# A change to a kernel

A Trainium2 kernel in raw Bass. Each change is traced through the code before it is run; then its result is given, and at the end why.

## The inputs

From the reference program:

~~~python
kernel_name = 'mk_hybrid_d1_jaxref_r4_aa5c6a'
~~~

The reference program's inputs, by name, type and shape:

~~~text
L0_attn_a_x: float32 [4, 1024, 256]
L0_attn_a_M_init: float32 [256, 256]
L0_attn_a_eta_w: float32 [256]
L0_attn_a_eta_b: float32 [1]
L0_attn_a_alpha_w: float32 [256]
L0_attn_a_alpha_b: float32 [1]
L0_attn_a_gate_w: float32 [256]
L0_attn_a_gate_b: float32 [1]
L0_attn_a_vg_w1: float32 [256, 256]
L0_attn_a_vg_w2: float32 [256, 256]
L0_attn_b_Wqkv: float32 [768, 256]
L0_attn_b_bqkv: float32 [768]
L0_attn_b_Wo: float32 [256, 256]
L0_attn_b_bo: float32 [256]
L0_ffn_gate_w: float32 [8, 256]
L0_ffn_w_gate: float32 [8, 256, 352]
L0_ffn_w_up: float32 [8, 256, 352]
L0_ffn_w_down: float32 [8, 352, 256]
L0_ffn_sw_gate: float32 [256, 352]
L0_ffn_sw_up: float32 [256, 352]
L0_ffn_sw_down: float32 [352, 256]
L0_ffn_shared_gate_w: float32 [1, 256]
~~~

## The kernel

This version passes the check below. Parts that the changes do not touch are left out, as marked.

~~~python
import concourse.bass as bass
from concourse import mybir
from contextlib import ExitStack
F32 = mybir.dt.float32
I32 = mybir.dt.int32
U32 = mybir.dt.uint32
BF16 = mybir.dt.bfloat16
ALU = mybir.AluOpType
ACT = mybir.ActivationFunctionType
AX = mybir.AxisListType
P = 128
B, S, D = 4, 1024, 256
TOKENS = B * S
NT = TOKENS // P
KD = D // P
E, TOPK, I = 8, 2, 352
SHARED = E
IP = -(-I // P) * P
KI = IP // P
NBT = (TOKENS * TOPK) // P + E
NB = NBT - 1
XW = D + 16
SRC = 6
AHEAD = 4
LOOK = 8
BESIDE = (TOKENS // P - LOOK) // LOOK
NA = LOOK + 16
PIECE = 8
GU = 2 * I
NS = NT + NB
EPS = 1e-5
def new_semaphore(nc, sems, name):
    sems.append(nc.alloc_semaphore(name))
    return sems[-1]
# ... lines 35 to 41 stand in the diff
    with ctx:
        sb = lambda n, s, d=F32: ctx.enter_context(nc.sbuf_tensor(f"{tag}_{n}", s, d))
# ... lines 44 to 53 stand in the diff
        yb = [row() for u in range(2)]
        mv = sb("mv", [P, NT, 2])
        rstd = sb("rstd", [P, NT])
        eps = sb("eps", [P, 1])
        lg = sb("lg", [P, NT, E + 1])
        EX = NT - LOOK
        extra_T = [row().rearrange("p (k t) -> p k t", k=KD) for u in range(2)]
# ... lines 61 to 63 left out
        iotab = sb("iotab", [1, NBT])
        one256 = sb("one256", [P, NT * E])
        choices = lambda: row().rearrange("p (t e) -> p t e", e=E)
        eq = choices()
        pk = [choices() for k in range(TOPK)]
        mx = [sb(f"mx{k}", [P, NT]) for k in range(TOPK)]
# ... lines 70 to 72 left out
        cw = sb("cw", [P, NT, XW - D])
        pick = sb("pick", [P, NBT, TOPK]); y_weight = sb("y_weight", [P, NBT])
        sg = sb("sg", [P, NT])
# ... lines 76 to 84 left out
        base = sb("base", [P, E])
        CH = TOPK * NT
        pos = sb("pos", [P, CH], I32); part_i = sb("part_i", [P, CH], I32)
        pos_p = sb("pos_p", [P, CH], BF16); pos_j = sb("pos_j", [P, CH], BF16)
        posf = sb("posf", [P, CH])
# ... lines 90 to 100 stand in the diff
        bexi = sb("bexi", [1, NBT], I32)
        ps = [ctx.enter_context(nc.psum_tensor(f"{tag}_ps{i}", [P, 512], F32)) for i in range(8)]
        psT, psH, psG, psU, psD = ps[0], ps[1], ps[2:4], ps[4:6], ps[6]
        psL = ps[7]
        psR = (ps[7][:, 0:NT * E], ps[7][:, NT * E:2 * NT * E])
        psI = ps[7][:, 0:2 * NBT]
# ... lines 107 to 110 left out
        bex_done = sem("bex_done"); slots_ready = sem("slots_ready"); inv_ready = sem("inv_ready"); inv_done = sem("inv_done")
        xn_stored = [sem(f"xn_stored{u}") for u in range(SRC)]
        due = sem("due")
        src_ready = sem("src_ready")
        src_loaded = [sem(f"src_loaded{u}") for u in range(SRC)]
        T_done = sem("T_done"); srcT_ready = sem("srcT_ready")
        g_done = sem("g_done"); u_done = sem("u_done"); silu_done = sem("silu_done")
        hid_ready = sem("hid_ready"); hT_done = sem("hT_done"); hidT_ready = sem("hidT_ready")
# ... lines 119 to 129 stand in the diff
        runs = []
        n = 0
        while n < NS:
            k, width = kind(n), UNROLL[kind(n)]
            like = n
            while NA <= n < LAST and like + 2 < NS and kind(n - 3) == kind(like + 2) == k:
                like += 1
            times = (like - n) // width
# ... lines 138 to 177 stand in the diff
                           allow_small_or_imprecise_dtypes=True)
            nc.gpsimd.iota(iotab[:, :], [[1, NBT]], base=0, channel_multiplier=0,
                           allow_small_or_imprecise_dtypes=True)
            nc.gpsimd.memset(one256[:, :], 1.0)
            nc.gpsimd.memset(upper[:, :], 1.0).then_inc(ones_set, 1)
            pool.wait_ge(ones_set, 1)
            nc.gpsimd.affine_select(out=upper[:, :], in_=upper[:, :], compare_op=ALU.is_gt, fill=0.0,
                                    base=0, pattern=[[1, P]], channel_multiplier=-1).then_inc(consts_done, 1)
            nc.gpsimd.iota(iota_p[:, :], [[1, P]], base=0, channel_multiplier=0, allow_small_or_imprecise_dtypes=True)
# ... lines 187 to 193 stand in the diff
                if j >= SRC:
                    pool.wait_ge(y_sent[u], j // SRC * 16)
                    pool.sem_inc(due, 1)
                nc.gpsimd.indirect_dma_start(
                    out=src[u][:, :], out_offset=None, in_=xn_d,
                    in_offset=bass.IndirectOffsetOnAxis(ap=slots_i[:, j, 0:1].bitcast(U32), axis=0)
# ... lines 200 to 213 stand in the diff
            pool.wait_ge(cw_stored, 16)
            for j in range(AHEAD):
                if j < 2:
                    pool.wait_ge(T_done, NA - 1 + j)
                fetch(j)
            for j in range(NB):
# ... lines 220 to 230 stand in the diff
            act.wait_ge(var_done, 1)
            nc.scalar.activation(rstd[:, :], mv[:, :, 1], ACT.Sqrt, bias=eps[:, :]).then_inc(std_done, 1)
            nc.scalar.preload_act_table(ACT.Silu)
# ... lines 234 to 239 left out
            def gates_out():
                act.wait_ge(lg_ready, 1)
                nc.scalar.activation(half_gate[:, LOOK:], lg[:, LOOK:, E], ACT.Tanh, scale=0.5).then_inc(sg_all, 1)
            def source_out(n, u):
                act.wait_ge(T_done, n + 1)
                nc.scalar.copy(srcT[u][:, :, :].rearrange("p k t -> p (k t)"), psT[:, 0:D]).then_inc(srcT_ready, 1)
# ... lines 246 to 254 left out
            def y_out(n, s, sent=None):
                act.wait_ge(d_done, n + 1)
                if sent is not None:
                    act.wait_ge(y_sent[(s - 2) % SRC], sent)
                nc.scalar.activation(yb[s % 2][:, :], psD[:, 0:D], ACT.Copy, scale=y_weight[:, bass.ds(n - NA, 1)]).then_inc(y_ready, 1)
# ... lines 260 to 262 left out
            def step(n, n0, u, k, i=0):
                here = n0 + u
                look = k == "shared" and n < LOOK
# ... lines 266 to 269 left out
                if 0 <= here - LOOK - 6 < CH // PIECE:
                    lanes(here - LOOK - 6)
                silu_step(n, (n0 + u) % 2)
# ... lines 273 to 275 left out
                if n0 + u + 1 < NS:
                    source_out(n + 1, (n0 + u + 1) % 2)
                if look:
                    extra_out(n * BESIDE + 2)
                if here == LOOK + 1:
# ... lines 281 to 297 left out
        def _(dve):
# ... lines 299 to 311 left out
            def extra(x):
# ... lines 313 to 315 left out
                normalise(2 + x % 4, LOOK + x).then_inc(x_src, 1)
# ... lines 317 to 331 left out
            def choice_weights():
# ... lines 333 to 335 left out
                last.then_inc(cw_ready, 1)
            def choose(k):
                over_e = lambda v: v[:, :, None].to_broadcast([P, NT, E])
                index = iota8[:, None, :].to_broadcast([P, NT, E])
                at = lg[:, :, 0:E] if k == 0 else lg2[:, :, :]
# ... lines 341 to 359 left out
            def counts():
                dve.wait_ge(rank_done, 1)
                flat = lambda v: v[:, :, :].rearrange("p e t -> p (e t)")
# ... lines 363 to 376 left out
                nc.vector.tensor_tensor_scan(bend[:, :], one256[:, 0:E], nblk[:, :], 0.0, ALU.mult, ALU.add)
                dve.drain()
                nc.vector.tensor_tensor(base[:, :], bend[:, :], nblk[:, :], ALU.subtract)
                dve.drain()
                nc.vector.scalar_tensor_tensor(base[:, :], base[:, :], float(P), exc[:, :, 0], ALU.mult, ALU.subtract)
                dve.drain()
            def positions():
                nc.vector.tensor_tensor(slot[:, :, :], exc[:, :, :],
                                        base[:, :, None].to_broadcast([P, E, NT]), ALU.add)
                dve.drain()
                nc.vector.tensor_tensor(slot[:, :, :], slot[:, :, :], by_e(psR[0]), ALU.add)
                dve.drain()
                for k in range(TOPK):
                    nc.vector.tensor_tensor(eq[:, :, :], pk[k][:, :, :], slot[:, :, :].rearrange("p e t -> p t e"), ALU.mult)
                    dve.drain()
                    nc.vector.tensor_reduce(posf[:, k * NT:(k + 1) * NT], eq[:, :, :], AX.X, ALU.add)
# ... lines 393 to 401 left out
            def one_hots(i):
# ... lines 403 to 408 left out
                nc.vector.tensor_tensor(hot_j[:, :, :], iota_j[:, None, :].to_broadcast([P, PIECE, NBT]),
                                        over(pos_j, NBT), ALU.is_equal).then_inc(hot_ready, 1)
# ... lines 411 to 413 left out
                nc.vector.tensor_tensor(hot_id[i % 2][:, :, 0, :], hot_j[:, :, :], over(tile1, NBT), ALU.mult)
                dve.drain().then_inc(inv_ready, 1)
            def slots():
                dve.wait_ge(inv_done, CH // PIECE)
                of_tile, of_lane = psI[:, 0:NBT], psI[:, NBT:2 * NBT]
                nc.vector.tensor_scalar(empty[:, :], of_tile, 0.0, None, ALU.is_equal)
                nc.vector.tensor_scalar(pick[:, :, 1], of_tile, float(NT), None, ALU.is_gt)
                nc.vector.tensor_scalar(place[:, :], of_tile, -1.0, None, ALU.add)
                dve.drain()
                nc.vector.scalar_tensor_tensor(place[:, :], of_lane, float(NT), place[:, :], ALU.mult, ALU.add)
                nc.vector.tensor_scalar(pick[:, :, 0], pick[:, :, 1], -1.0, 1.0, ALU.mult, ALU.add)
# ... lines 425 to 432 stand in the diff
                dve.drain()
                nc.vector.tensor_reduce(bex[:, :], ble[:, :, :], AX.X, ALU.add)
                dve.drain()
                nc.vector.tensor_scalar(bexi[:, :], bex[:, :], float(E - 1), None, ALU.min).then_inc(bex_done, 1)
            def weight_of(n, u):
                mine = pick[:, bass.ds(n - NA, 1), :].rearrange("p a k -> p (a k)")
                nc.vector.scalar_tensor_tensor(mine, src[u][:, D:D + TOPK], 1.0, mine, ALU.mult, ALU.mult,
                                               accum_out=y_weight[:, bass.ds(n - NA, 1)])
            def hidden(n, u, routed=None):
                dve.wait_ge(u_done, n + 1)
                if routed is not None:
                    weight_of(n, routed)
                dve.wait_ge(silu_done, n + 1)
                nc.vector.tensor_tensor(hid[u][:, 0:I], silu[u][:, :], psU[u][:, 0:I], ALU.mult).then_inc(hid_ready, 1)
            def add_shared(n, u, t):
# ... lines 448 to 456 stand in the diff
                dve.wait_ge(T_done, n - 1)
                if isinstance(n, int) and 2 <= n < LOOK + 2:
                    dve.wait_ge(xn_stored[u], n // 2 * 16)
                normalise(u, t).then_inc(src_ready, 1)
            def step(n, n0, u, k, between=None):
                ahead, here = n0 + u + 2, n0 + u
                if kind(ahead) == "shared":
                    source(n + 2, here % 2, n + 2)
                if k == "shared" and n < LOOK:
                    gate_of(n)
                if k == "shared" and n < LOOK:
                    for x in range(n * BESIDE + 4, min(n * BESIDE + 4 + BESIDE, EX)):
                        extra(x)
                if here + 1 < NS:
                    hidden(n + 1, (here + 1) % 2, buffer(here + 1, 0, "routed") if kind(here + 1) == "routed" else None)
                if between is not None:
                    between()
                if k == "shared":
# ... lines 475 to 481 left out
            finding = {LOOK: choose_first, LOOK + 1: lambda: choose(1), LOOK + 2: counts, LOOK + 3: positions,
                       FOUND - 1: block_experts, FOUND: slots}
            for n in range(NA):
                i = n - LOOK - 4
                if i == 0:
                    choice_weights()
                step(n, n, 0, "shared", finding.get(n, (lambda: one_hots(i)) if 0 <= i < CH // PIECE else None))
            for n0, times, k in runs:
                if k == "routed":
                    if times:
                        with dve.Fori(0, times) as i:
                            for u in range(UNROLL[k]):
# ... lines 494 to 520 stand in the diff
                for k in range(KD):
                    last = nc.tensor.transpose(bank[:, k * P:(k + 1) * P], src[u][:, k * P:(k + 1) * P], ident[:, :])
                return last
            def extra_in(x):
# ... lines 525 to 531 left out
            def extra_logits(x):
                pe.wait_ge(x_srcT, x + 1)
                for k in range(KD):
                    last = nc.tensor.matmul(psL[:, x * (E + 1):(x + 1) * (E + 1)], extra_T[x % 2][:, k, :],
                                            W["gate_up"][:, k, (E + 1) * GU:], start=(k == 0), stop=(k == KD - 1))
                if x == EX - 1:
                    last.then_inc(l_lg, 1)
            def ranks():
                pe.wait_ge(chosen, 2)
                flat = both[:, :, :].rearrange("p t e -> p (t e)")
                nc.tensor.matmul(psR[0], upper[:, :], flat, start=True, stop=True)
                nc.tensor.matmul(psR[1], ones[:, :], flat, start=True, stop=True).then_inc(rank_done, 1)
# ... lines 544 to 547 left out
                    last = nc.tensor.matmul(psI, hot_p[i % 2][:, c, :], hot_id[i % 2][:, c, :, :].rearrange("p a j -> p (a j)"),
                                            start=(i == 0 and c == 0), stop=(i == CH // PIECE - 1 and c == PIECE - 1))
                last.then_inc(inv_done, 1)
            def rows_in(n, b, k, loaded):
# ... lines 552 to 558 stand in the diff
                    pe.wait_ge(srcT_ready, n)
                if isinstance(n, int) and 0 < n <= LOOK:
                    pe.wait_ge(x_srcT, (n - 1) * BESIDE + 2)
                transpose_rows(psT, b).then_inc(T_done, 1)
            def gate_up(n, u, e):
                pe.wait_ge(srcT_ready, n + 1)
                if not (isinstance(n, int) and n < 2):
                    pe.wait_ge(hid_ready, n - 1)
                if isinstance(n, int) and 2 <= n < LOOK + 2:
                    pe.wait_ge(sg_done, n - 1)
                shared = isinstance(e, int) and e == SHARED
                look = isinstance(n, int) and n < LOOK
                for half, (bank, done) in enumerate(((psG, g_done), (psU, u_done))):
                    first = I * (1 - half) if shared else I * half
                    width = I + E + 1 if look and half == 0 else I
                    for k in range(KD):
                        last = nc.tensor.matmul(bank[u][:, 0:width], srcT[u][:, k, :],
                                                W["gate_up"][:, k, bass.ds(e * GU + first, width)],
# ... lines 577 to 582 left out
            def hidden_T(n, u):
                pe.wait_ge(hid_ready, n + 1)
                if not (isinstance(n, int) and n == 0):
                    pe.wait_ge(hidT_ready, n)
                for k in range(KI):
                    last = nc.tensor.transpose(psH[:, k * P:(k + 1) * P], hid[u][:, k * P:(k + 1) * P], ident[:, :])
                last.then_inc(hT_done, 1)
            def down(n, u, e, before):
                pe.wait_ge(hidT_ready, n + 1)
                if before == "shared":
                    pe.wait_ge(d_used, n)
                elif before == "routed":
                    pe.wait_ge(y_ready, n - NA)
                elif before == "late":
                    pe.wait_ge(d_used, n - NB)
                for k in range(KI):
                    last = nc.tensor.matmul(psD[:, 0:D], hidT[u][:, k, :], W["down"][:, k, e, :],
                                            start=(k == 0), stop=(k == KI - 1))
                last.then_inc(d_done, 1)
            def expert(n, k):
                if k != "routed":
                    return SHARED
                return pe.value_load(bexi[0:1, bass.ds(n - NA, 1)], min_val=0, max_val=E - 1)
            def step(n, n0, u, k, i=0, known=None, more=False):
                here = n0 + u
                here_e, before_e = known if known is not None else (expert(n, k), None)
# ... lines 609 to 635 left out
            pe.wait_ge(weights_loaded[0], weights_loaded[1])
# ... lines 637 to 658 left out
def memory_phase(nc, tag, X, x_loaded, stats, ident, ones, work, m0T, w1T, w2T, weights_loaded, rates_w, rates_b, gate_w, gate_b, later_loads):
# ... lines 660 to 662 left out
    with ctx:
        sb = lambda n, s, d=F32: ctx.enter_context(nc.sbuf_tensor(f"{tag}_{n}", s, d))
        sem = lambda n: new_semaphore(nc, sems, f"{tag}_{n}")
        xT = sb("xT", [P, KD, NC, B, XC])
        km = sb("km", [P, KD, ROWS + 2])
        flat = work[:, :, :].rearrange("p t d -> p (t d)")
# ... lines 669 to 700 left out
        ps = [ctx.enter_context(nc.psum_tensor(f"{tag}_ps{i}", [P, 512], F32)) for i in range(8)]
# ... lines 702 to 722 left out
        def _(pool):
# ... lines 724 to 733 left out
            nc.gpsimd.affine_select(out=esel[:, 0, :], in_=esel[:, 0, :], compare_op=ALU.is_equal, fill=0.0,
                                    base=0, pattern=[[0, P]], channel_multiplier=1)
            nc.gpsimd.affine_select(out=esel[:, 1, :], in_=esel[:, 1, :], compare_op=ALU.is_equal, fill=0.0,
                                    base=-1, pattern=[[0, P]], channel_multiplier=1).then_inc(consts, 1)
# ... lines 738 to 806 left out
        def _(dve):
# ... lines 808 to 857 left out
            dve.wait_ge(*weights_loaded)
# ... lines 859 to 882 left out
            nc.vector.tensor_tensor(kks[:, :], kk2[:, 0, :], kk2[:, 1, :], ALU.add).then_inc(kk_ready, 1)
            with dve.Fori(0, NC // 2) as tt:
                for u in range(2):
# ... lines 886 to 889 left out
                    nc.vector.tensor_reduce(ea[:, t, :], sig[u][:, :, 0:CHUNK], AX.X, ALU.add).then_inc(ea_ready, 1)
# ... lines 891 to 912 left out
            def step(tq, v, no_result, first=False):
# ... lines 914 to 929 left out
                for j in range(KD):
                    dve.wait_ge(h_ready, t * KD + (j + 1))
                    nc.vector.tensor_reduce(hs[:, j, :], h[q][:, j, :, c, :], AX.X, ALU.add).then_inc(hs_ready, 1)
# ... lines 933 to 943 left out
                nc.vector.tensor_tensor(prods[:, :, :], prod[:, 0, :, :], prod[:, 1, :, :], ALU.add).then_inc(prods_ready, 1)
# ... lines 945 to 977 left out
            def result(tq, v, i):
                t = pair_tile(tq, v, i)
                dve.wait_ge(f_done, tq * 8 + (v - 2) * 2 + (i + 1))
                nc.vector.tensor_tensor(X[:, t, :], X[:, t, :], psF[:, 0:D], ALU.add).then_inc(f_used, 1)
# ... lines 982 to 991 left out
        def _(pe):
# ... lines 993 to 1016 left out
            nc.tensor.matmul(psK[:, 2 * ROWS:2 * ROWS + 1], ones[:, :], m0n[:, :], start=True, stop=True).then_inc(sc_done, 1)
# ... lines 1018 to 1114 left out
HEADS, HD = 16, 16
GROUP = 4
# ... lines 1117 to 1123 left out
PART_RUNS = [(0, PARTS, 0, 0), (3, 2, 0, 1), (5, 1, 0, 2)]
# ... lines 1125 to 1128 left out
UNITS = QT * GROUP
SLOTS = 2 * QT
SHARE = UNITS // SLOTS
LEAD = 4
# ... lines 1133 to 1160 left out
def load_one(sp, a, b, g, n, qk_d, v_d):
# ... lines 1162 to 1165 left out
    row, count, q_part, k_part = PART_RUNS[i]
# ... lines 1167 to 1175 left out
        last = nc.tensor.matmul(out[j:j + 32, :], stationary[:, j:j + 32], moving, start=True, stop=True,
                                tile_position=(0, j), skip_group_check=True)
# ... lines 1178 to 1202 left out
        last = nc.tensor.matmul(bank[0:GROUP * 3, q * P:(q + 1) * P],
                                a.mx3[:, v * (QT // 2) + q, :, :].rearrange("p r c -> p (r c)"),
                                identb[:, :], start=True, stop=True)
# ... lines 1206 to 1218 left out
        sb = lambda n, s, d=F32: ctx.enter_context(nc.sbuf_tensor(f"{tag}_{n}", s, d))
        sem = lambda n: new_semaphore(nc, sems, f"{tag}_{n}")
# ... lines 1221 to 1223 left out
def qkv_phase(nc, tag, X, stats, ident, identb, wqk, wv, bqk, bv, weights_loaded, a, qk_d, v_d):
# ... lines 1225 to 1227 left out
    with ctx:
        sb = lambda n, s, d=F32: ctx.enter_context(nc.sbuf_tensor(f"{tag}_{n}", s, d))
        sem = lambda n: new_semaphore(nc, sems, f"{tag}_{n}")
# ... lines 1231 to 1237 left out
        ps = [ctx.enter_context(nc.psum_tensor(f"{tag}_ps{i}", [P, 512], F32)) for i in range(6)]
# ... lines 1239 to 1249 left out
        early = [(0, v) for v in range(UNITS)] + [(1, v) for v in range(LEAD * SHARE)]
# ... lines 1251 to 1256 left out
        def _(sp):
            for c in range(NCH):
                u = c % 2
                b, half = divmod(c, NCH // B)
                for m in range(NM):
                    sp.wait_ge(lo_ready, c * NM + m + 1)
                    for i in range(P // (HD * GROUP)):
                        rows = slice(i * HD * GROUP, (i + 1) * HD * GROUP)
                        sp.dma_start(qk_d[m // KD, b, m % KD * (NG // KD) + i, :, :, :, half * CW:(half + 1) * CW]
                                     .rearrange("s d r t -> (d r) s t"), parts[u][m][rows, :, :]).then_inc(parts_stored[u], 16)
# ... lines 1267 to 1298 left out
        def _(act):
# ... lines 1300 to 1315 left out
            act.wait_ge(*weights_loaded)
# ... lines 1317 to 1330 left out
        def _(dve):
# ... lines 1332 to 1341 left out
            def rows(c):
# ... lines 1343 to 1351 left out
            dve.wait_ge(*weights_loaded)
            for c in range(NCH):
# ... lines 1354 to 1359 left out
                for m in range(NM):
# ... lines 1361 to 1363 left out
                    nc.vector.scalar_tensor_tensor(rest[m][:, :], psQ[m % 2][:, :], bqk[:, m:m + 1],
                                                   parts[u][m][:, part_at(m, 0), :], ALU.add, ALU.subtract).then_inc(rest_ready, 1)
                    maxima(c, m)
                for j in range(CT):
                    dve.wait_ge(v_done, c * CT + j + 1)
                    nc.vector.tensor_tensor(vt[u][j][:, :, 0:HD],
                                            psV[j % 2][:, 0:D].rearrange("p (h d) -> p h d", d=HD),
                                            bv[:, :].rearrange("p (h d) -> p h d", d=HD), ALU.add).then_inc(v_ready, 1)
                    maxima(c, NM + j)
        @block.tensor
        def _(pe):
# ... lines 1375 to 1390 left out
            pe.wait_ge(*weights_loaded)
# ... lines 1392 to 1436 left out
def scores_phase(nc, tag, X, ident, identb, bo, a, qk_d, v_d, O):
# ... lines 1438 to 1440 left out
    with ctx:
        sb = lambda n, s, d=F32: ctx.enter_context(nc.sbuf_tensor(f"{tag}_{n}", s, d))
        sem = lambda n: new_semaphore(nc, sems, f"{tag}_{n}")
# ... lines 1444 to 1553 left out
        def _(pe):
# ... lines 1555 to 1569 left out
            def sums(b, g, s, part, first=False):
# ... lines 1571 to 1637 left out
def out_projection_phase(nc, tag, X, stats, ident, wo, weights_loaded, O):
# ... lines 1639 to 1641 left out
    with ctx:
        sb = lambda n, s, d=F32: ctx.enter_context(nc.sbuf_tensor(f"{tag}_{n}", s, d))
        sem = lambda n: new_semaphore(nc, sems, f"{tag}_{n}")
        o = [sb(f"o{u}", [P, D]) for u in range(4)]
        oT = [sb(f"oT{u}", [P, KD, P]) for u in range(2)]
        psT = [ctx.enter_context(nc.psum_tensor(f"{tag}_psT{u}", [P, 512], F32)) for u in range(2)]
# ... lines 1648 to 1664 left out
        def _(dve):
            with dve.Fori(0, NT // 4) as tt:
                for u in range(4):
                    t = tt * 4 + u
                    dve.wait_ge(y_done, t + 1)
                    nc.vector.tensor_tensor(X[:, t, :], X[:, t, :], psY[u % 2][:, 0:D], ALU.add).then_inc(y_used, 1)
                    dve.wait_ge(y_used, t + 1)
                    nc.vector.bn_stats(stats[:, t, :], X[:, t, :])
        @block.tensor
        def _(pe):
            def transposes(t, u, first=False):
# ... lines 1676 to 1678 left out
                for k in range(KD):
                    last = nc.tensor.transpose(psT[u % 2][:, k * P:(k + 1) * P], o[u][:, k * P:(k + 1) * P], ident[:, :])
# ... lines 1681 to 1690 left out
            pe.wait_ge(*weights_loaded)
# ... lines 1692 to 1700 left out
def memory_moe_attention_moe_kernel(nc, x, m0T, w1T, w2T, rates_w, rates_b, gate_w, gate_b,
                                    gate_up, down_a, down_b, wqk, wv, wo, bqk, bv, bo, out):
    ctx = ExitStack()
    with ctx:
        def alloc(where, name, shape, dtype=F32):
            return where.enter_context(nc.sbuf_tensor(name, shape, dtype))
        X = alloc(ctx, "X", [P, NT, D])
        stats = alloc(ctx, "stats", [P, NT, 6])
        ident = alloc(ctx, "ident", [P, P]); identb = alloc(ctx, "identb", [P, P], BF16)
        ones = alloc(ctx, "ones", [P, P])
        work = alloc(ctx, "work", [P, NT, D])
        W = {}
# ... lines 1713 to 1719 stand in the diff
        x_loaded = [sem(f"x_loaded{q}") for q in range(B)]; memory_loaded = sem("memory_loaded"); moe_loaded = sem("moe_loaded"); experts_loaded = sem("experts_loaded")
        attention_loaded = sem("attention_loaded"); zero_ready = sem("zero_ready")
        ident_ready = sem("ident_ready"); wo_loaded = sem("wo_loaded")
        def load_down(sp, down, loaded):
# ... lines 1724 to 1726 left out
        with first_half:
# ... lines 1728 to 1731 left out
            W["down"] = alloc(first_half, "W_down1", [P, KI, E + 1, D])
            W["gate_up"] = alloc(first_half, "W_gate_up1", [P, KD, (E + 1) * GU + E + 1])
            def later_loads(sp):
                sp.dma_start(W["gate_up"][:, :, :], gate_up).then_inc(moe_loaded, 16)
                sp.wait_ge(zero_ready, 1)
                load_down(sp, W["down"], moe_loaded)
                for dst, src in ((Wqk, wqk), (Wv, wv)):
                    sp.dma_start(dst[:, :, :], src).then_inc(attention_loaded, 16)
# ... lines 1740 to 1742 left out
            with nc.Block() as block:
                @block.sync
                def _(sp):
                    for q, loaded in enumerate(x_loaded):
                        tiles = slice(q * NT // len(x_loaded), (q + 1) * NT // len(x_loaded))
                        sp.dma_start(X[:, tiles, :], x[:, tiles, :]).then_inc(loaded, 16)
                    for dst, src in ((M0, m0T), (W1, w1T), (W2, w2T), (Rw, rates_w)):
                        sp.dma_start(dst[:, :, :], src).then_inc(memory_loaded, 16)
# ... lines 1751 to 1754 left out
                def _(dve):
                    nc.vector.memset(W["down"][I % P:P, I // P, :, :], 0.0)
                    nc.vector.memset(ones[:, :], 1.0)
                    dve.drain().then_inc(zero_ready, 1)
                @block.gpsimd
                def _(pool):
                    nc.gpsimd.memset(ident[:, :], 0.0).then_inc(ident_ready, 1)
                    pool.wait_ge(ident_ready, 1)
                    nc.gpsimd.affine_select(out=ident[:, :], in_=ident[:, :], compare_op=ALU.not_equal, fill=1.0,
                                            base=0, pattern=[[-1, P]], channel_multiplier=1).then_inc(ident_ready, 1)
# ... lines 1765 to 1771 stand in the diff
        with second_half:
            W["down"] = alloc(second_half, "W_down2", [P, KI, E + 1, D])
            W["gate_up"] = alloc(second_half, "W_gate_up2", [P, KD, (E + 1) * GU + E + 1]); Wo = alloc(second_half, "Wo", [P, KD, D])
            with nc.Block() as block:
                @block.vector
                def _(dve):
                    nc.vector.memset(W["down"][I % P:P, I // P, :, :], 0.0)
                    dve.drain().then_inc(zero_ready, 1)
                @block.sync
                def _(sp):
                    sp.dma_start(Wo[:, :, :], wo).then_inc(wo_loaded, 16)
                    sp.dma_start(W["gate_up"][:, :, :], gate_up).then_inc(experts_loaded, 16)
# ... lines 1784 to 1790 stand in the diff
    from concourse.bass_utils import run_bass_kernel_spmd
    a = {name: np.asarray(v) for name, v in inputs.items()}
    mem = lambda n: a["L0_attn_a_" + n]
    att = lambda n: a["L0_attn_b_" + n]
    moe = lambda n: a["L0_ffn_" + n]
    tiles = lambda w: w.reshape(-1, P, w.shape[-1]).transpose(1, 0, 2)
    wqkv = att("Wqkv").reshape(HEADS, 3, HD, D)
    bqkv = att("bqkv").reshape(HEADS, 3, HD)
    by_group = lambda v: v.reshape(NG, GROUP, *v.shape[1:])
    experts = lambda n: np.concatenate([moe("w_" + n), moe("sw_" + n)[None]])
    routed = np.concatenate([moe("w_gate"), moe("w_up")], axis=2).transpose(1, 0, 2).reshape(D, E * GU)
    router = np.concatenate([moe("gate_w"), moe("shared_gate_w")]).T
    gate_up = np.concatenate([routed, moe("sw_up"), moe("sw_gate"), router], axis=1)
    down = experts("down")
    arrays = {
        "x": mem("x").reshape(NT, P, D).transpose(1, 0, 2),
        "m0T": tiles(mem("M_init").T), "w1T": tiles(mem("vg_w1").T), "w2T": tiles(mem("vg_w2").T),
        "rates_w": tiles(np.stack([mem("eta_w"), mem("alpha_w")], 1)),
        "rates_b": np.concatenate([mem("eta_b"), mem("alpha_b")]).reshape(2, 1),
        "gate_w": mem("gate_w").reshape(KD, P).T, "gate_b": mem("gate_b").reshape(1, 1),
        "gate_up": tiles(gate_up),
        "down_a": down[:, :I // P * P].reshape(E + 1, I // P, P, D).transpose(2, 1, 0, 3),
        "down_b": down[:, I // P * P:].transpose(1, 0, 2),
        "wqk": tiles(by_group(wqkv[:, 0:2]).transpose(4, 2, 0, 3, 1).reshape(D, 2 * D)),
        "wv": tiles(wqkv[:, 2].transpose(2, 0, 1).reshape(D, D)), "wo": tiles(att("Wo").T),
        "bqk": by_group(bqkv[:, 0:2]).transpose(2, 0, 3, 1).reshape(2 * KD, P).T,
        "bv": bqkv[:, 2].reshape(1, D), "bo": att("bo").reshape(1, D),
    }
    nc = bacc.Bacc("TRN2", target_bir_lowering=False, num_devices=1)
    feeds, args = {}, []
    for name, v in arrays.items():
# ... lines 1822 to 1828 stand in the diff
~~~

## The check

Each version is built for the chip and then run in the instruction-level simulator with its race detector on. The run must end, and the outputs must be finite and agree with the reference within bounds. A version can fail by a data race, a semaphore race, a deadlock, NaN or inf, wrong values, a read of memory that it has not written, or a refusal by the build. The simulator fills memory that was never written with NaN and refuses most reads of bytes that still belong to an earlier tile. The race detector takes semaphore waits and drains, with what follows from them, as order. Queue order serves between TensorE's matmuls and transposes, except in the row-tile case below; on another engine it does not order a compute instruction's write after an earlier compute instruction's read, whatever the distance. It also counts as data races, when nothing orders them, two engines on one PSUM bank and 32-partition quadrant, reads included; two matmuls from different row tiles of one tiling mode into one bank and quadrant; and two Pool instructions in which different Q7 cores both read or both write the same 16 partitions, the cores being counted from each operand's start partition. A wait on an engine's compute instruction covers its earlier compute instructions. Most reads of SBUF or PSUM bytes last written under another tensor's name are refused, padding included.

## Change 1, to the kernel above

~~~diff
--- before.py
+++ after.py
@@ -35,7 +35,7 @@
 def release(nc, sems):
     nc.clear_and_free_semaphores(sems)
     nc.all_engine_barrier()
-def ffn_phase(nc, tag, X, stats, ident, ones, work, W, weights_loaded, xn_d, acc, last=False):
+def ffn_phase(nc, tag, X, stats, ident, ones, work, W, weights_loaded, xn_d, ys, out=None):
     ctx = ExitStack()
     sems = []
     ctx.callback(release, nc, sems)
@@ -44,10 +44,14 @@
         sem = lambda n: new_semaphore(nc, sems, f"{tag}_{n}")
         GS = 4
         flat = work[:, :, :].rearrange("p t d -> p (t d)")
-        rows = iter(range(-(-SRC * XW // D), NT))
+        GOT = 3
+        SRCL = 4
+        srcT = [flat[:, u * D:(u + 1) * D].rearrange("p (k t) -> p k t", k=KD) for u in range(2)]
+        src = [flat[:, 2 * D + u * XW:2 * D + (u + 1) * XW] for u in range(SRC)]
+        assert 2 * D + SRCL * XW <= (NT - GOT * GS * TOPK) * D
+        got = [work[:, NT - (g + 1) * GS * TOPK:NT - g * GS * TOPK, :].rearrange("p (t k) d -> p t k d", k=TOPK) for g in range(GOT)]
+        rows = iter(range(-(-(2 * D + SRC * XW) // D), NT))
         row = lambda: work[:, next(rows), :]
-        src = [flat[:, u * XW:(u + 1) * XW] for u in range(SRC)]
-        srcT = [row().rearrange("p (k t) -> p k t", k=KD) for u in range(2)]
         silu = [sb(f"silu{u}", [P, I]) for u in range(2)]
         hid = [sb(f"hid{u}", [P, IP]) for u in range(2)]
         hidT = [sb(f"hidT{u}", [P, KI, P]) for u in range(2)]
@@ -90,11 +94,11 @@
         iota_p = sb("iota_p", [P, P], BF16); iota_j = sb("iota_j", [P, NBT], BF16)
         tile1 = sb("tile1", [P, CH], BF16)
         lane = sb("lane", [P, 1])
-        dump = sb("dump", [P, 1])
+        dump = sb("dump", [P, NBT])
         hot_p = [sb(f"hot_p{u}", [P, PIECE, P], BF16) for u in range(2)]
         hot_j = sb("hot_j", [P, PIECE, NBT], BF16)
         hot_id = [sb(f"hot_id{u}", [P, PIECE, 2, NBT], BF16) for u in range(2)]
-        place = sb("place", [P, NBT]); empty = sb("empty", [P, NBT])
+        place = sb("place", [P, NBT]); empty = sb("empty", [P, NBT]); row_of = sb("row_of", [P, NBT])
         slots_i = sb("slots_i", [P, NBT, 2], I32)
         ble = sb("ble", [1, NBT, E])
         bex = sb("bex", [1, NBT])
@@ -119,11 +123,12 @@
         d_done = sem("d_done"); d_used = sem("d_used")
         y_ready = sem("y_ready")
         y_sent = [sem(f"y_sent{u}") for u in range(SRC)]
-        acc_set = sem("acc_set"); cw_ready = sem("cw_ready"); cw_stored = sem("cw_stored")
+        cw_ready = sem("cw_ready"); cw_stored = sem("cw_stored")
         hot_ready = sem("hot_ready"); lane_done = sem("lane_done")
-        late_loaded = [sem(f"late_loaded{u}") for u in range(SRC)]
-        x_back = [sem(f"x_back{g}") for g in range(NT // GS)]
-        late_sent = sem("late_sent")
+        late_loaded = [sem(f"late_loaded{u}") for u in range(SRCL)]
+        got_loaded = [sem(f"got_loaded{g}") for g in range(GOT)]
+        got_used = [sem(f"got_used{g}") for g in range(GOT)]
+        by_pool = sem("by_pool"); pool_half = sem("pool_half"); by_dve = sem("by_dve"); out_stored = sem("out_stored")
         LAST = NA + NB
         kind = lambda n: "shared" if n < NA else "routed" if n < LAST else "late"
         UNROLL = {"shared": 2, "routed": SRC, "late": 2}
@@ -138,40 +143,46 @@
             runs.append((n, times, k))
             n += max(times * width, 1)
         tile = lambda n, k: n if k == "shared" else n - NB
-        buffer = lambda n0, u, k: (n0 + u) % 2 if k == "shared" else (n0 - NA + u) % SRC if k == "routed" else (n0 - LAST + u) % SRC
+        buffer = lambda n0, u, k: (n0 + u) % 2 if k == "shared" else (n0 - NA + u) % SRC if k == "routed" else (n0 - LAST + u) % SRCL
         sent_by = lambda u: 16 * len(range(u, NB, SRC))
         FOUND = LOOK + 4 + CH // PIECE + 1
-        summed = acc[0:TOKENS, :].rearrange("(p t) d -> p t d", t=NT)
+        results = ys[0:TOPK * TOKENS, :].rearrange("(p t k) d -> p t k d", t=NT, k=TOPK)
+        NG4 = NT // GS
+        POOLS = (2, 4, 6)
         kept = xn_d.rearrange("(p t) d -> p t d", t=NT)
         block = ctx.enter_context(nc.Block())
         @block.sync
         def _(sp):
-            def sum_from(t):
-                sp.dma_start(summed[:, t:t + GS, :], X[:, t:t + GS, :]).then_inc(acc_set, 16)
-            for t in range(NA, NT, GS):
-                sum_from(t)
             for n in range(LOOK):
                 sp.wait_ge(src_ready, n + 1)
                 sp.dma_start(kept[:, n, 0:D], src[n % 2][:, 0:D]).then_inc(xn_stored[n % 2], 16)
                 for x in range(n * BESIDE, (n + 1) * BESIDE):
                     sp.wait_ge(x_src, x + 1)
                     sp.dma_start(kept[:, LOOK + x, 0:D], src[2 + x % 4][:, 0:D]).then_inc(xn_stored[2 + x % 4], 16)
-            for t in range(0, NA, GS):
-                if t == LOOK:
-                    sp.wait_ge(cw_ready, 1)
-                    sp.dma_start(kept[:, :, D:XW], cw[:, :, :]).then_inc(cw_stored, 16)
-                sp.wait_ge(d_used, t + GS)
-                sum_from(t)
-            for l in range(NT - NA):
-                sp.wait_ge(hid_ready, NB + NA + l - SRC + 1 if l >= SRC else NA + (NB - 1 - l) // SRC * SRC + l + 1)
-                sp.dma_start(src[l % SRC][:, 0:D], kept[:, NA + l, 0:D]).then_inc(late_loaded[l % SRC], 16)
+            sp.wait_ge(cw_ready, 1)
+            sp.dma_start(kept[:, :, D:XW], cw[:, :, :]).then_inc(cw_stored, 16)
+            for l in range(SRCL):
+                sp.wait_ge(hid_ready, NA + (NB - 1 - l) // SRC * SRC + l + 1)
+                sp.dma_start(src[l][:, 0:D], kept[:, NA + l, 0:D]).then_inc(late_loaded[l], 16)
             for u in range(SRC):
                 sp.wait_ge(y_sent[u], sent_by(u))
-            if last:
-                sp.wait_ge(late_sent, 16 * (NT - NA))
-            else:
-                for t in [*range(NA, NT, GS), *range(0, NA, GS)]:
-                    sp.dma_start(X[:, t:t + GS, :], summed[:, t:t + GS, :]).then_inc(x_back[t // GS], 16)
+            for g in range(GOT):
+                sp.dma_start(got[g][:, :, :, :], results[:, g * GS:(g + 1) * GS, :, :]).then_inc(got_loaded[g], 16)
+            for l in range(SRCL, NT - NA):
+                sp.wait_ge(hid_ready, LAST + l - SRCL + 1)
+                sp.dma_start(src[l % SRCL][:, 0:D], kept[:, NA + l, 0:D]).then_inc(late_loaded[l % SRCL], 16)
+            for g in range(GOT, NG4):
+                sp.wait_ge(got_used[g % GOT], g // GOT)
+                sp.dma_start(got[g % GOT][:, :, :, :], results[:, g * GS:(g + 1) * GS, :, :]).then_inc(got_loaded[g % GOT], 16)
+            if out is not None:
+                for g in range(NG4):
+                    if g in POOLS:
+                        sp.wait_ge(by_pool, POOLS.index(g) + 1)
+                    else:
+                        sp.wait_ge(by_dve, len([f for f in range(g + 1) if f not in POOLS]))
+                    sp.wait_ge(d_used, min((g + 1) * GS, NT))
+                    sp.dma_start(out[:, g * GS:(g + 1) * GS, :], X[:, g * GS:(g + 1) * GS, :]).then_inc(out_stored, 16)
+                sp.wait_ge(out_stored, 16 * NG4)
         @block.gpsimd
         def _(pool):
             nc.gpsimd.iota(iota8[:, :], [[1, E]], base=-E, channel_multiplier=0,
@@ -187,7 +198,7 @@
             nc.gpsimd.iota(iota_j[:, :], [[1, NBT]], base=0, channel_multiplier=0, allow_small_or_imprecise_dtypes=True)
             nc.gpsimd.iota(tile1[:, :], [[1, CH]], base=1, channel_multiplier=0, allow_small_or_imprecise_dtypes=True)
             nc.gpsimd.iota(lane[:, :], [[1, 1]], base=0, channel_multiplier=1, allow_small_or_imprecise_dtypes=True)
-            nc.gpsimd.iota(dump[:, :], [[1, 1]], base=TOKENS + 1, channel_multiplier=1,
+            nc.gpsimd.iota(dump[:, :], [[P, NBT]], base=TOPK * (TOKENS + 1), channel_multiplier=1,
                            allow_small_or_imprecise_dtypes=True).then_inc(consts_done, 1)
             def fetch(j):
                 u = j % SRC
@@ -200,14 +211,10 @@
                 ).then_inc(src_loaded[u], 16)
             def send(j):
                 pool.wait_ge(y_ready, j + 1)
-                if j == 0:
-                    pool.wait_ge(acc_set, 16 * (NT // GS))
-                else:
-                    pool.wait_ge(y_sent[(j - 1) % SRC], ((j - 1) // SRC + 1) * 16)
                 pool.sem_inc(due, 1)
                 nc.gpsimd.indirect_dma_start(
-                    out=acc, out_offset=bass.IndirectOffsetOnAxis(ap=slots_i[:, j, 1:2].bitcast(U32), axis=0),
-                    in_=yb[j % 2][:, :], in_offset=None, compute_op=ALU.add).then_inc(y_sent[j % SRC], 16)
+                    out=ys, out_offset=bass.IndirectOffsetOnAxis(ap=slots_i[:, j, 1:2].bitcast(U32), axis=0),
+                    in_=yb[j % 2][:, :], in_offset=None).then_inc(y_sent[j % SRC], 16)
             pool.wait_ge(slots_ready, 1)
             for u in range(SRC):
                 pool.wait_ge(xn_stored[u], 16 * (LOOK // 2 if u < 2 else EX // 4))
@@ -220,11 +227,17 @@
                 if j + AHEAD < NB:
                     fetch(j + AHEAD)
                 send(j)
-            if last:
-                pool.wait_ge(y_sent[(NB - 1) % SRC], sent_by((NB - 1) % SRC))
-                for t in range(NA, NT):
-                    pool.wait_ge(d_used, t + 1)
-                    pool.dma_start(summed[:, t, :], X[:, t, :], accum_op=ALU.add).then_inc(late_sent, 16)
+            for g in POOLS:
+                at, t = got[g % GOT], g * GS
+                pool.wait_ge(got_loaded[g % GOT], 16 * (g // GOT + 1))
+                pool.wait_ge(d_used, min(t + GS, NA))
+                nc.gpsimd.tensor_tensor(at[:, :, 0, :], at[:, :, 0, :], at[:, :, 1, :], ALU.add).then_inc(pool_half, 1)
+                pool.wait_ge(pool_half, POOLS.index(g) + 1)
+                if t >= NA:
+                    pool.wait_ge(d_used, t + GS)
+                nc.gpsimd.tensor_tensor(X[:, t:t + GS, :], X[:, t:t + GS, :], at[:, :, 0, :], ALU.add).then_inc(by_pool, 1)
+                pool.wait_ge(by_pool, POOLS.index(g) + 1)
+                pool.sem_inc(got_used[g % GOT], 1)
         @block.scalar
         def _(act):
             nc.scalar.preload_act_table(ACT.Sqrt)
@@ -425,8 +438,11 @@
                 dve.drain()
                 nc.vector.scalar_tensor_tensor(place[:, :], pick[:, :, 1], -float(NT), place[:, :], ALU.mult, ALU.add)
                 dve.drain()
-                nc.vector.scalar_tensor_tensor(slots_i[:, :, 1], empty[:, :], dump[:, :], place[:, :], ALU.mult, ALU.add)
-                nc.vector.tensor_scalar(slots_i[:, :, 0], place[:, :], 0.0, None, ALU.max).then_inc(slots_ready, 1)
+                nc.vector.tensor_scalar(slots_i[:, :, 0], place[:, :], 0.0, None, ALU.max)
+                nc.vector.scalar_tensor_tensor(row_of[:, :], place[:, :], float(TOPK), pick[:, :, 1], ALU.mult, ALU.add)
+                nc.vector.tensor_tensor(empty[:, :], empty[:, :], dump[:, :], ALU.mult)
+                dve.drain()
+                nc.vector.tensor_tensor(slots_i[:, :, 1], empty[:, :], row_of[:, :], ALU.add).then_inc(slots_ready, 1)
             def block_experts():
                 nc.vector.tensor_tensor(ble[:, :, :], bend[0:1, None, :].to_broadcast([1, NBT, E]),
                                         iotab[:, :, None].to_broadcast([1, NBT, E]), ALU.is_le)
@@ -448,9 +464,14 @@
                 dve.wait_ge(d_done, n + 1)
                 nc.vector.scalar_tensor_tensor(X[:, t, :], psD[:, 0:D], sg[:, bass.ds(t, 1)], X[:, t, :],
                                                ALU.mult, ALU.add).then_inc(d_used, 1)
-            def shared_alone(n, t):
-                dve.wait_ge(d_done, n + 1)
-                nc.vector.tensor_scalar(X[:, t, :], psD[:, 0:D], sg[:, t:t + 1], None, ALU.mult).then_inc(d_used, 1)
+            def combine(g):
+                at, t = got[g % GOT], g * GS
+                dve.wait_ge(got_loaded[g % GOT], 16 * (g // GOT + 1))
+                nc.vector.tensor_tensor(at[:, :, 0, :], at[:, :, 0, :], at[:, :, 1, :], ALU.add)
+                dve.drain()
+                nc.vector.tensor_tensor(X[:, t:t + GS, :], X[:, t:t + GS, :], at[:, :, 0, :], ALU.add).then_inc(by_dve, 1)
+                dve.wait_ge(by_dve, len([f for f in range(g + 1) if f not in POOLS]))
+                dve.sem_inc(got_used[g % GOT], 1)
             def row_stats(t):
                 nc.vector.bn_stats(stats[:, t, :], X[:, t, :])
             def source(n, u, t):
@@ -494,27 +515,24 @@
                                 step(i * UNROLL[k] + (n0 + u), n0, u, k)
                     else:
                         step(n0, n0, 0, k)
+            def finish(g):
+                if g in POOLS:
+                    dve.wait_ge(by_pool, POOLS.index(g) + 1)
+                else:
+                    combine(g)
+                if out is None:
+                    for t in range(g * GS, (g + 1) * GS):
+                        row_stats(t)
+            turn = {2: (0,), 3: (1,), 4: (2,), 5: (3,), 6: (4,), 7: (5,)}
             for n in range(LAST, NS):
                 t = n - NB
                 step(n, n, 0, "late")
-                if last:
-                    dve.wait_ge(acc_set, 16 * (NT // GS))
-                    shared_alone(n, t)
-                    continue
-                if t >= NA + 2:
-                    dve.wait_ge(d_used, t)
-                    row_stats(t - 1)
-                early = (t - NA - 2) * GS
-                if 0 <= early < NA:
-                    dve.wait_ge(x_back[early // GS], 16)
-                    for e in range(early, early + GS):
-                        row_stats(e)
-                dve.wait_ge(x_back[t // GS], 16)
                 add_shared(n, n % 2, t)
-            if not last:
-                dve.wait_ge(d_used, NT)
-                for t in [NA, NT - 1]:
-                    row_stats(t)
+                for g in turn.get(t - NA, ()):
+                    finish(g)
+            dve.wait_ge(d_used, NT)
+            for g in (7, 6):
+                finish(g)
         @block.tensor
         def _(pe):
             def transpose_rows(bank, u):
@@ -552,7 +570,7 @@
                 if k == "routed":
                     pe.wait_ge(src_loaded[b], loaded)
                 elif k == "late":
-                    pe.wait_ge(late_loaded[b], 16 * ((n - LAST) // SRC + 1))
+                    pe.wait_ge(late_loaded[b], 16 * ((n - LAST) // SRCL + 1))
                 else:
                     pe.wait_ge(src_ready, n + 1)
                 if not (isinstance(n, int) and n == 0):
@@ -1713,7 +1731,7 @@
         Wqk = alloc(ctx, "Wqk", [P, KD, 2 * D]); Wv = alloc(ctx, "Wv", [P, KD, D])
         Bqk = alloc(ctx, "Bqk", [P, 2 * KD]); Bv = alloc(ctx, "Bv", [P, D]); Bo = alloc(ctx, "Bo", [P, D])
         xn_d = nc.dram_tensor("normalised_rows", [TOKENS, XW], F32).ap()
-        sums = nc.dram_tensor("sums", [TOKENS + P, D], F32).ap()
+        ys = nc.dram_tensor("expert_rows", [TOPK * TOKENS + NBT * P, D], F32).ap()
         qk_d = nc.dram_tensor("query_key_parts", [2, B, NG, PARTS, HD, GROUP, S], BF16).ap()
         v_d = nc.dram_tensor("values", [B, P, QT, HEADS * VC], F32).ap()
         sem = lambda n: ctx.enter_context(nc.semaphore(n))
@@ -1765,7 +1783,7 @@
                     pool.wait_ge(ident_ready, 2)
                     nc.gpsimd.tensor_copy(identb[:, :], ident[:, :])
             memory_phase(nc, "mem", X, x_loaded, stats, ident, ones, work, M0, W1, W2, (memory_loaded, 16 * 7), Rw, Rb, Gw, Gb, later_loads)
-            ffn_phase(nc, "moe1", X, stats, ident, ones, work, W, (moe_loaded, 16 * 3), xn_d, sums)
+            ffn_phase(nc, "moe1", X, stats, ident, ones, work, W, (moe_loaded, 16 * 3), xn_d, ys)
         attention_phase(nc, "att", X, stats, ident, identb, Wqk, Wv, Bqk, Bv, Bo, (attention_loaded, 16 * 5),
                         qk_d, v_d, work)
         second_half = ExitStack()
@@ -1784,7 +1802,7 @@
                     sp.wait_ge(zero_ready, 2)
                     load_down(sp, W["down"], experts_loaded)
             out_projection_phase(nc, "out", X, stats, ident, Wo, (wo_loaded, 16), work)
-            ffn_phase(nc, "moe2", X, stats, ident, ones, work, W, (experts_loaded, 16 * 3), xn_d, out, True)
+            ffn_phase(nc, "moe2", X, stats, ident, ones, work, W, (experts_loaded, 16 * 3), xn_d, ys, out)
 def kernel(**inputs):
     import numpy as np
     import concourse.bacc as bacc
@@ -1822,7 +1840,7 @@
         v = np.ascontiguousarray(v)
         feeds[f"in_{name}_dram"] = v
         args.append(nc.dram_tensor(f"in_{name}_dram", v.shape, mybir.dt.from_np(v.dtype), kind="ExternalInput").ap())
-    args.append(nc.dram_tensor("out_0_dram", (TOKENS + P, D), F32, kind="ExternalOutput").ap())
+    args.append(nc.dram_tensor("out_0_dram", (P, NT, D), F32, kind="ExternalOutput").ap())
     memory_moe_attention_moe_kernel(nc, *args)
     r = run_bass_kernel_spmd(nc, [feeds], core_ids=[0])
-    return r.results[0]["out_0_dram"][:TOKENS].reshape(P, NT, D).transpose(1, 0, 2).reshape(B, S, D)
+    return r.results[0]["out_0_dram"].transpose(1, 0, 2).reshape(B, S, D)
~~~

### Trace

1. Hunks in order.
- `ffn_phase` takes `ys, out=None`.
- `work` is cut anew: `srcT` first, then `src`, then three `got` windows.
- `dump` widens and `row_of` is new.
- The semaphores `acc_set`, `x_back` and `late_sent` go; `got_loaded`, `got_used`, `by_pool`, `pool_half`, `by_dve` and `out_stored` come; `late_loaded` shrinks to 4.
- The late `buffer` goes modulo `SRCL`.
- SP is rewritten: no running sums, loads of `got`, stores of `out`.
- The `dump` iota changes. `send` becomes a plain scatter without serialisation. Pool gains a combine loop.
- `slots` gets new index arithmetic. `combine` and `finish` replace `shared_alone` and the `x_back` code.
- The PE late wait uses `SRCL`. The DRAM tensors, the calls and the host output change.

2. Constants: NT=32, NBT=72, NB=71, NA=24, LAST=95, NS=103, XW=272, EX=24. `srcT` takes floats 0 to 511 of `work`, and `src[u]` starts at 512+272u, ending at 2144. `rows` starts at ceil(2144/256)=9; before it was row 7 plus two rows for `srcT`, so the remaining rows begin at 9 as before. The assert gives 512+1088=1600 against (32-24)*256=2048. `got[0]` is rows 24-31, `got[1]` 16-23, `got[2]` 8-15. `src[4]` and `src[5]` are not late buffers, and `src[5]` overlaps row 8.

3. Can a `got` load overwrite something live? SP first runs `sp.wait_ge(y_sent[u], sent_by(u))` for all six. The counts for u=0..4 are 12 sends and for u=5 they are 11, totalling 71. All scatters have then read `yb`, and every block was transposed and weighted. The printed row users (`extra_T`, `eq`, `pk`, `yb`) finish before that. Further row users may stand in the omitted lines 61-63 and 70-72, which cannot be checked. The late stage uses `srcT` and `src[0..3]`, below float 1600.

4. Index arithmetic. For k=1, `of_tile` is 33+t, so `pick[...,1]` is 1 and `place` is lane*32+t. `row_of` is 2*place+k. `results` is `(p t k)` with t=32, k=2, which is the same row. An empty slot has place -1 and row_of -2; adding 8194+p+128j gives 8192+p+128j. The highest is 8192+127+128*71=17407, and `ys` has 8192+9216=17408 rows. Every value is exact in fp32.

5. Is `ys[0:8192]` wholly written? Each of the 8192 choices has one position, and sum of ceil(count/128) over 8 experts is at most 71 blocks, which `NB` sends. Each choice row gets one write, and dump rows are distinct by p and j.

6. Dropping the wait on the previous send lets scatters j-1 and j fly together. Plain scatters may share no row, and step 5 shows they share none, so real addresses do not meet. Whether the detector takes an indirect write as the whole tensor is not shown; that remains a risk. `yb[j%2]` is guarded by `act.wait_ge(y_sent[(s - 2) % SRC], sent)`, whose callers are omitted, but the old send wait never protected the ACT write either. On `y_sent[u]`, send j+6 needs y_out(j+6), which comes after y_out(j+2) waited for send j, so two increments do not overlap.

7. DVE hazards in `slots`. `row_of` and the in-place `empty` multiply follow a drain and precede another; the final add reads both afterwards. `weight_of` later writes `pick`, read by the `row_of` instruction; the new drain lies between. `slots_i[:, :, 0]` is covered by the later instruction's `slots_ready`. The fp32 to int32 output form was already in use.

8. Late loads. For l=0, `hid_ready` must be 24+66+1=91, meaning block 66, the last in buffer 0, is hidden; l=3 needs 94, block 69. `weight_of` precedes that increment on DVE. For l=4..7 the values are 96..99, meaning n=95..98 are done, and PE transposed them earlier. PE waits `16*((n-LAST)//4+1)`: n=99 gives 32, matching. `kept` was stored before the Pool's `xn_stored` waits, from which the chain to `hid_ready` follows.

9. Deadlock? SP's `y_sent` waits need down(94) only, while n=95..98 are already preloaded. DVE's step 97 runs hidden(98), so l=7 can issue; only then does `finish(0)` run, needing `got_loaded[0]` of 16, issued before l=4. Then:
- n=98 runs `finish(1)`.
- n=99 waits `by_pool` 1, which needs `got_loaded[2]` 16 and `d_used` 12.
- n=100 needs load 3, after `got_used[0]` 1 from group 0.
- n=101 waits `by_pool` 2: load 4 needs `got_used[1]` 1 from group 1.
- n=102 needs load 5, after Pool's group 2.
- Load 6 needs `got_used[0]` 2 from group 3, and load 7 needs `got_used[1]` 2 from Pool's group 4.
- After `d_used` 32, `finish(7)` needs `got_loaded[1]` 48; group 6 on Pool needs `got_loaded[0]` 48 and `d_used` 28.

No cycle appears.

10. `got_used` is incremented by both DVE and Pool. Could another increment meet a wait? On slot 1, Pool's group 4 increment needs load 4, which SP issues only after its wait of 1; group 7 likewise follows the wait of 2. Slots 0 and 2 behave alike. One load per slot is in flight, so no partial count reaches 16, 32 or 48 early.

11. Races on X. Pool writes X[8:12], [16:20] and [24:28] after `d_used` 12, 20 (both below 24) and 28; those waits cover the DVE writers and the much earlier `normalise` reads. Pool's second add waits `pool_half`, so it is ordered after the first. DVE's `combine` drains between its two adds, which also completes earlier `add_shared` writes. `dve.wait_ge(by_dve, ...)` precedes `row_stats`; for Pool groups `by_pool` does. Counts for `by_dve` are 1,2,3,4,5 at g=0,1,3,5,7. Groups 0-7 each appear once, so all 32 stats are rewritten for attention.

12. Output. SP waits `by_pool` or `by_dve` and `d_used` for each group, then stores X, and `out_stored` reaches 128 at eight stores. `out` is (P,NT,D), and the host transpose matches the input layout. `add_shared` keeps the residual in X and adds the shared result, so residual + shared + two expert rows is complete once.

13. Operands: Pool's adds use SBUF only, fp32, from partition 0. SBUF grows about 572 bytes; the total cannot be formed. The early `cw` store waits for `cw_ready` after all `xn` stores, and nothing before it depends on later SP work.

14. Weighing: no certain fault appears. The riskiest new access is the overlapping scatters into `ys`, closed by the unique rows from `row_of` and `dump`; the `got` windows are closed by the six `y_sent` waits. What is left is the detector's view of indirect writes and the unseen rows. The forecast is a pass.

Verdict before the run: it passes the check (chance of passing: 77 in 100).

### Result

The version passed the check.

## Why change 1 passed

A near version failed with a data race:

~~~text
RaceCondition: Single-core race (core 0)
READ(work) without proper synchronization with prior op WRITE(work) that updates moe1_late_loaded0 to 32, but this READ only waited on moe1_late_loaded0 >= 16. The prior op is SDMA packets on HWDGE queue of SP (qSPDynamicHW) engines 0,1,2,3,4,5,6,7,8,9,10,11,12,13,14,15 (#59 on engine 0).
Prior Instruction I-2752 :  SP DMACopy wait:S[moe1_hid_ready]>=96 out=[dt.float32@work_set+512:[[8192, 128], [1, 256]]] in=[dt.float32@normalised_rows_set+7616:[[8704, 128], [1, 256]]] queue=qSPDynamicHW mode=Copy oob_is_err=True cce_op=AluOpType.bypass single_packet=False ant_dge_precooked=True  update:S[moe1_late_loaded0]+=16
[cut]
~~~

From that version to this one:

~~~diff
--- before.py
+++ after.py
@@ -571,5 +571,5 @@
                     pe.wait_ge(src_loaded[b], loaded)
                 elif k == "late":
-                    pe.wait_ge(late_loaded[b], 16 * ((n - LAST) // SRC + 1))
+                    pe.wait_ge(late_loaded[b], 16 * ((n - LAST) // SRCL + 1))
                 else:
                     pe.wait_ge(src_ready, n + 1)
~~~

The late sources now rotate through four buffers where six stood: `buffer` ends in `(n0 - LAST + u) % SRCL`, and SP loads `src[l % SRCL]` on `late_loaded[l % SRCL]`. With `SRCL = 4`, buffer 0 is filled for l=0 and again for l=4. The PE wait must use the same modulus. For n=99, `16 * ((n - LAST) // SRCL + 1)` is 32, so the transposes read the second load; n=100 to 102 do the same on buffers 1 to 3.

The near version kept `SRC` in that one line. For n=99 it gives 4 // 6 + 1 = 1, so PE waited for only 16, which the l=0 load had met. The message shows this: the write raises `moe1_late_loaded0` to 32, waits `moe1_hid_ready` >= 96 (95+4-4+1) and fills `work_set+512`, the start of `src[0]`, from offset 7616 = 28*272, tile 28. The read waited only for 16.

The reverse direction holds as well: the l=4 load waits until hidden(95) is done, after PE transposed that source. The deciding rule is in the message: a read must be ordered after the write it needs, here by a wait for the semaphore value that this write brings. The DMA skill page also makes the full count the sign of landed data. In the kernel before the change, both sides used `SRC`, so they agreed.

The trace in hindsight. The forecast was right. Step 8 decided it: it recounted the late wait at n=99 as 32, against a ring of four loads, and found the reverse guard `hid_ready` 96 to 99. The pass settles step 6's doubt for the checker: scatters in flight together, with unique rows, raise no race. It also settles step 3's doubt for the checker: no row user in the left-out lines conflicts with the `got` loads in this run. Those two points rested on unseen lines or on the detector's unseen handling of indirect writes. Behaviour on a chip was not run.

To carry over. When a change shortens a buffer ring, recount every modulus and division tied to it, on the loader, the buffer choice and the consumer's wait, at the first reuse of a buffer.
